# A change to a kernel

A Trainium2 kernel in raw Bass. Each change is traced through the code before it is run; then its result is given, and at the end why.

## The inputs

From the reference program:

~~~python
kernel_name = 'mk_metaformer_d2_conv_nchw256_r2_0f2673'
~~~

The reference program's inputs, by name, type and shape:

~~~text
x: float32 [2, 128, 48, 48]
L0_conv_qkv_w: float32 [384]
L0_conv_qkv_b: float32 [384]
L0_conv_out_w: float32 [128, 128]
L0_conv_pos_table: float32 [225, 8]
L0_ffn_router_w: float32 [8, 128]
L0_ffn_w1: float32 [8, 128, 128]
L0_ffn_b1: float32 [8, 128]
L0_ffn_w2: float32 [8, 128, 128]
L0_ffn_b2: float32 [8, 128]
L1_conv_W1: float32 [1, 1, 9, 1, 1]
L1_conv_W2: float32 [32, 1, 9, 9]
L1_conv_conv1_w: float32 [32, 128]
L1_conv_conv1_b: float32 [32]
L1_conv_conv2_w: float32 [128, 32]
L1_conv_conv2_b: float32 [128]
L1_conv_gn1_g: float32 [32]
L1_conv_gn1_b: float32 [32]
L1_conv_gnm_g: float32 [32]
L1_conv_gnm_b: float32 [32]
L1_conv_gn2_g: float32 [128]
L1_conv_gn2_b: float32 [128]
L1_ffn_gate_w: float32 [128, 16]
L1_ffn_gate_b: float32 [16]
L1_ffn_w1: float32 [16, 128, 256]
L1_ffn_w2: float32 [16, 128, 256]
L1_ffn_w3: float32 [16, 256, 128]
~~~

## The kernel

This version passes the check below. Parts that the changes do not touch are left out, as marked.

~~~python
import concourse.bass as bass
from concourse import mybir
from contextlib import ExitStack
def metaformer_program(nc, x_tok, params, consts, pos_bias, out_wT, conv1_wT, conv2_wT, w2_rows, w1_conv,
                       router_wT, gate_wT, gate_b, moe0_w1, moe0_w2, moe0_b1, moe0_b2, moe1_w12, moe1_w3, pad_rows, out):
    fp32 = mybir.dt.float32
    i32 = mybir.dt.int32
    ALU = mybir.AluOpType
    ACT = mybir.ActivationFunctionType
    AX = mybir.AxisListType.X
    ds = bass.ds
    P = 128
    NB = 2
    IMG = 48
    NT = IMG * IMG
    TT = NT // P
# ... lines 17 to 25 left out
    NG = TT // TG
    EX = (8, 16)
    RING = 4
    GW = 1
    BITS = 4
    J = -(-((2 * NT + (P - 1) * EX[1]) // P) // RING) * RING
    WORDS = J // RING
    EMAX = max(EX)
    DG = TG * P
    DN = NB * NG * EX[0]
    DLAG, DRING = 4, 5
    ROWS = EX[0] * TG
    XR = P + 2
    YRING = 2 * TT // RING
# ... lines 40 to 45 left out
    with ctx:
        def sb(name, shape, dt=fp32):
            return ctx.enter_context(nc.sbuf_tensor(name, shape, dt))
        def S(name):
            if name not in names:
                names[name] = ctx.enter_context(nc.semaphore(name))
            return names[name]
        banks = [ctx.enter_context(nc.psum_tensor(f"bank{i}", [P, 512], fp32)) for i in range(8)]
# ... lines 54 to 57 left out
        XT = [sb(f"residual{b}", [P, TT, P]) for b in range(NB)]
# ... lines 59 to 69 left out
        W3 = sb("w3", [P, EX[1], 2, P])
# ... lines 71 to 75 left out
        CM = [sb(f"chan_major{b}", [P, NT]) for b in range(NB)]
# ... lines 77 to 80 left out
        YR = [gath[:, k * P:(k + 1) * P] for k in range(YRING * RING)]
# ... lines 82 to 88 left out
        TOEP = sb("toeplitz", [P, KA * KX, P])
        CON = sb("consts", [P, 5 * P + HEADS // 2 + 2 + 32 + 7 * 32 + EMAX + J + TT + RING + TT])
        IDN, TRI, ONE, G2, G8 = (CON[:, k * P:(k + 1) * P] for k in range(5))
# ... lines 92 to 117 left out
        RT = sb("route", [P, 6, EMAX * TT])
        RS = sb("route_small", [P, 8, EMAX])
# ... lines 120 to 122 left out
        EPK = [sb(f"experts_of_tiles{b}", [P, WORDS], i32) for b in range(NB)]
# ... lines 124 to 128 left out
        GSLOT = [sb(f"gate_of_slot{b}", [P, J]) for b in range(NB)]
# ... lines 130 to 135 left out
        XTS, SG, HID = carve(2, P), carve(2, 256), carve(4, 256)
        W12S = [CM[0][:, k * 512:(k + 1) * 512].rearrange("p (a c) -> p a c", c=P) for k in range(RING)]
# ... lines 138 to 141 left out
        o = EX[1] * 512
        HB = [big[:, o + k * DG:o + (k + 1) * DG] for k in range(DRING)]
        XG = [big[:, o + h * RING * XR:o + (h + 1) * RING * XR].rearrange("p (r c) -> p r c", c=XR) for h in range(2)]
        XS = [XG[h][:, r, 0:P] for h in range(2) for r in range(RING)]
        YL = [[a[:, k * 6 * P:(k + 1) * 6 * P] for a in pair for k in range(NG // 2)]
              for pair in (QY, [t[:, :, :].rearrange("p t c -> p (t c)") for t in TNR])]
        GST = sb("gn_stats", [P, 6, 6])
        GVB = [sb(f"gn_values{b}", [P, 12]) for b in range(NB)]
        def of_step(a, wy, hf):
            return a[:, :].rearrange("p (r w h q) -> p r w h q", w=HW_, h=2, q=Q)[:, wy, :, hf, :]
        def attend(step, n):
            def at(k):
                b, s = divmod(n - k, STEPS)
                return (n - k, b, s // 2) if 0 <= b < NB else None
            step(n % 2, at)
        block = ctx.enter_context(nc.Block())
        def groups(kind, *where):
            return [(kind, *where, g) for g in range(NG)]
        def every(start, step, pieces):
            return [(start + int(k * step), piece) for k, piece in enumerate(pieces)]
        def taps(b, first, last):
            return [("XT", b, m, min(m + 3, last)) for m in range(first, last, 3)]
        def normed(*ln):
            return [("LN", *ln), ("SQ", *ln), ("LV", *ln), *groups("LT", *ln)]
        def choice(l, b, first, last):
            return [("RC", l, b, k) for k in range(first, last)]
        def routing(l, b):
            return [*normed("LR", l, b), *groups("RT", l, b), ("LG", l, b), ("RC", l, b, 0), ("RE", l, b)]
        def beside(kind, first, last, pieces):
            marks = {}
            for n, piece in pieces:
                marks.setdefault(n, []).append(piece)
            assert all(first <= n < last for n in marks)
# ... lines 175 to 180 stand in the diff
        order += [*groups("LNA", 0), *[("KE", 0, g) for g in KEYS_FIRST + QUERIES_FIRST], *[("QE", 0, g) for g in QUERIES_FIRST + KEYS_FIRST]]
        order += [("EDGE", 0), *groups("ST", 1), ("LN", "LNA", 1), ("SQ", "LNA", 1), ("LV", "LNA", 1)]
        order += beside("A", 0, shared + 8, [
            *every(0, 1, groups("LT", "LNA", 1)), *every(4, 3, groups("LNA", 1)), *every(4, 3, groups("KE", 1)), (20, ("EDGE", 1)),
            *every(12, 4, groups("YA", 0)), *every(13, 4, groups("YS", 0)),
            (34, ("LN", "LR", 0, 0)), (34, ("SQ", "LR", 0, 0)), (35, ("LV", "LR", 0, 0)), *every(36, 1, groups("LT", "LR", 0, 0)),
            *every(37, 1.5, groups("RT", 0, 0)), (46, ("LG", 0, 0)), (47, ("RC", 0, 0, 0)), (47, ("RE", 0, 0)), *every(48, 1, choice(0, 0, 1, 6)),
            (53, ("RX", 0)), *every(36, 4, groups("YA", 1)[:5]), *every(37, 4, groups("YS", 1)[:5])])
        order += [("TO",), ("YA", 1, NG - 1), ("YS", 1, NG - 1), ("LN", "LR", 0, 1)]
        order += beside("D", 0, half + DLAG, [
            (3, ("SQ", "LR", 0, 1)), (3, ("LV", "LR", 0, 1)), *every(5, 2, groups("LT", "LR", 0, 1)), *every(7, 2, groups("RT", 0, 1)),
            *every(2, 4, groups("AN", "LR", 0, 0)), (19, ("LG", 0, 1)), (20, ("RC", 0, 1, 0)), (21, ("RE", 0, 1)), *every(22, 1, choice(0, 1, 1, 6)),
# ... lines 193 to 212 stand in the diff
        t_banks = []
        for n, inside in enumerate(in_attention):
            t_banks.append(n if n < NG else 0 if inside else 1 - t_banks[-1])
        t_turn = [t_banks[NG:n].count(k) for n, k in enumerate(t_banks)]
# ... lines 217 to 224 stand in the diff
            k = on_act(*ph)
            eng.wait_ge(S("ln_done_act" if k else "ln_done_dve"), lt_of[k].index(ph) + 1)
        def ln_wait_all(eng, *ln):
            for k in (False, True):
                mine = [g for g in range(NG) if on_act(*ln, g) == k]
                if mine:
                    ln_wait(eng, *ln, mine[-1])
# ... lines 232 to 242 left out
        def t_wait_all_read(eng, *ph):
            last = [group_no[(*ph, g)] for g in range(NG)]
            for k in sorted({t_banks[n] for n in last}):
                t_wait_read(eng, max(n for n in last if t_banks[n] == k))
        def t_read(ins, n):
            ins.then_inc(S(f"t_read{t_banks[n]}"), 1)
        def normed_group(pe, *ph):
            kind, *where, b, g = ph
            ln_wait(pe, *normed_by[kind], *where, b, g)
            pe_group(pe, group_no[ph], [TN[b][:, g * TG + k, :] for k in range(TG)])
        def pe_group(pe, n, srcs):
            t_wait_bank(pe, n)
            for k, a in enumerate(srcs):
                ins = nc.tensor.transpose(t_bank(n)[:, k * P:(k + 1) * P], a, IDN)
# ... lines 257 to 264 stand in the diff
        def through_buffer(h):
# ... lines 266 to 268 left out
        def y_rows_out(eng, b):
            last = b * (J // RING) + J // RING - 1
            for k in range(YRING):
                eng.wait_ge(S(f"y_sent{k}"), 16 * RING * ((last - k) // YRING + 1))
        def run(**phases):
            for name, *where in order:
                if name in phases:
                    phases[name](*where)
        def tile_groups(eng, b, step, lag, experts=True):
            E = EX[1]
            words = EPK[b]
            held = eng.alloc_register(name=f"word_before_{eng.engine.name}{b}") if experts else None
            top = 2 ** (BITS * RING) - 1
            word = {}
            def group(q, h, w, first=False, last=False):
                word["before"] = eng.snap(held, min_val=0, max_val=top) if experts and not first else None
                def load():
                    if experts and not last:
                        word["now"] = eng.value_load(words[0:1, ds(w, 1)], min_val=0, max_val=top)
                for r in range(RING if not last else lag):
                    def expert(k):
                        slot = r - k
                        bits = word["now"] if slot >= 0 else word["before"]
                        shift = BITS * (slot % RING)
                        return (bits >> shift) & (E - 1) if shift else bits & (E - 1)
                    step(q * RING + r, r, h, expert, load)
                if experts and not last:
                    eng.reg_mov(held, word["now"])
            n = J // RING
            turns = (n - 2) // 2
            group(0, 0, 0, first=True)
            group(1, 1, 1)
            with eng.Fori(1, turns + 1) as turn:
                for h in range(2):
                    group(turn * 2 + h, h, turn * 2 + h)
# ... lines 304 to 309 stand in the diff
                width = TG if b == 0 else TT
                for t in range(0, TT, width):
                    sp.dma_start(XT[b][:, t:t + width, :], x_tok[b][:, t:t + width, :]).then_inc(S(f"x_in{b}{t // width}"), 16)
# ... lines 313 to 344 left out
            def values(n):
                b, s = divmod(n, STEPS)
                row, hf = divmod(s, 2)
# ... lines 348 to 362 left out
            def combine_rows(b):
# ... lines 364 to 367 left out
                sp.dma_start(CMT[b][0:ROWS, :, :], comb_dram[b].rearrange("(g r) p -> r g p", r=ROWS)).then_inc(S(f"comb_rows{b}"), 16)
            def gates(k):
                b, q = divmod(k, 2 * NG)
                if k >= 3:
                    sp.wait_ge(S("gated"), 4 * (k - 2))
                rows = comb_dram[b][q * 4 * TG:(q + 1) * 4 * TG, :].rearrange("r p -> (r p)")
                sp.dma_start(GB_[k % 3].rearrange("p e n -> p (e n)"), rows.unsqueeze(0).broadcast_to([P, 4 * DG])).then_inc(S(f"gates{k % 3}"), 16)
# ... lines 375 to 380 stand in the diff
                    sp.wait_ge(S("tails_read"), max(q - 1, 0) + b * (J // RING))
                sp.dma_start(XG[q % 2], xs[q]).then_inc(S(f"xs_in{q % 2}"), 16)
            def returned_rows(b):
                y_rows_out(sp, b)
                for k in range(NB if b == 0 else 0):
                    t_wait_all_read(sp, "XZ", k)
# ... lines 387 to 425 left out
            sp.wait_ge(S("out_stored"), 16 * NB * NG)
        @block.gpsimd
        def _(pool):
            nc.gpsimd.memset(HP[0][:, :, :], 0.0).then_inc(S("pad_zero"), 1)
            nc.gpsimd.memset(PTB, 0.0).then_inc(S("pt_zero"), 1)
            def toeplitz():
                pool.wait_ge(S("consts_in"), 64)
                for b in range(NB):
                    nc.gpsimd.tensor_scalar(TNR[b][:, :, P], HOME, 1.0, None, ALU.mult).then_inc(S("homes_set"), 1)
                    nc.gpsimd.tensor_scalar(NEXT[b][:, :, 0], HOME, float(TG), None, ALU.add).then_inc(S("homes_set"), 1)
# ... lines 436 to 448 left out
                    nc.gpsimd.tensor_tensor(blk, blk, BAND[32 * r:32 * r + 32, :], ALU.add).then_inc(S("toeplitz"), 1)
# ... lines 450 to 460 left out
            def shift(n):
# ... lines 462 to 473 left out
            def att(hf, at):
# ... lines 475 to 481 left out
                if at(-2):
                    queries(*at(-2))
            def add_normed(*ph):
                *ln, g = ph
# ... lines 486 to 491 stand in the diff
                    pool.wait_ge(S("gelu"), n + 1)
                    if n % 4 == 0:
                        pool.wait_ge(S(f"gates{k % 3}"), 16 * (k // 3 + 1))
                    nc.gpsimd.tensor_tensor(HB[n % DRING], HB[n % DRING], GB_[k % 3][:, n % 4, :], ALU.mult).then_inc(S("gated"), 1)
            def pad(b):
                if b == 1:
                    pool.wait_ge(S("y_used"), DN)
                    nc.gpsimd.memset(HP[1][:, :, :], 0.0).then_inc(S("pad_zero"), 1)
            def scatter(b):
# ... lines 501 to 510 left out
                for h in range(2):
                    part = slice(h * half, (h + 1) * half)
                    pool.wait_ge(S(f"first_sent{b}{h}"), 16 * half)
                    nc.gpsimd.tensor_scalar(TNR[b][:, part, P:XR], NEXT[b][:, part, :], 1.0, None, ALU.mult).then_inc(S("second_tails"), 1)
# ... lines 515 to 529 stand in the diff
                hf = n % 2
                if n == STEPS:
                    t_wait_all_read(pe, "LNA", b)
# ... lines 533 to 571 left out
            def att(hf, at):
# ... lines 573 to 582 left out
            def attended(b, g):
                pe.wait_ge(S("attn_y"), b * NW + 2 * g + 2)
                pe_group(pe, group_no[("YA", b, g)], [QY[b][:, (g * TG + k) * P:(g * TG + k + 1) * P] for k in range(TG)])
            def logits(l, b):
                E, n = EX[l], group_no[("LG", l, b)]
# ... lines 588 to 594 left out
            def comb_rows(b):
# ... lines 596 to 601 left out
            def dense(n):
# ... lines 603 to 614 left out
                def ym(n):
# ... lines 616 to 629 left out
                    ins.then_inc(S("y_used"), 1)
                if n < DN:
                    hid(n)
                if n >= DLAG:
                    ym(n - DLAG)
# ... lines 635 to 670 stand in the diff
                    ok = lambda k: not isinstance(j, int) or 0 <= j - k < J
                    if ok(0):
                        tx(j, r, h)
                    if ok(2):
                        hid(j - 2, (r + 2) % RING)
                    if r == 0:
# ... lines 677 to 683 stand in the diff
                    pe.wait_ge(S("gn_read"), n)
                pe.wait_ge(S("gn_in"), n + 1)
                nc.tensor.matmul(gn_cols((name, b)), mat, GVB[b][:, 0:2], start=True, stop=True).then_inc(S("gn_sum"), 1)
            def conv1(b):
                t_wait_all_read(pe, "XG", b)
                if b == 0:
                    pe.wait_ge(S("o_out"), NB * STEPS)
                else:
                    pe.wait_ge(S("gelu"), DN)
# ... lines 693 to 698 left out
            def taps(b, first, last):
                if first == 0:
                    pe.wait_ge(S("hp_ready"), b + 1)
                    if b == 0:
                        pe.wait_ge(S("toeplitz"), 4)
                    else:
                        pe.wait_ge(S("y_read"), NB * NG)
                for m in range(first, last):
                    hh, n = divmod(m, KA * KX)
                    a, kx = divmod(n, KX)
                    ins = nc.tensor.matmul(banks[TAP[b][hh]][:, 0:HALF], TOEP[:, n, :],
                                           HP[b][:, hh * NW // 2 + a:hh * NW // 2 + a + NW // 2, kx:kx + IMG],
                                           start=(n == 0), stop=(n == KA * KX - 1))
                if last == 2 * KA * KX:
                    ins.then_inc(S("conv2"), 1)
            def conv2(b, n):
# ... lines 715 to 722 left out
                nc.tensor.matmul(banks[UP[b][n % k]][:, 0:HALF], C2W[32 * r:32 * r + 32, :], HC[b][32 * r:32 * r + 32, hh, :],
                                 start=True, stop=True).then_inc(S("up"), 1)
            def conv_sum(b, g):
# ... lines 726 to 736 stand in the diff
                *ln, g = ph
                ln, b = tuple(ln), ln[-1]
                if not on_act(*ph):
                    return
                lv = ln_set(ln)
                act.wait_ge(S("ln_coef"), lns.index(ln) + 1)
# ... lines 743 to 751 left out
            def lna(b, g):
# ... lines 753 to 789 left out
            def att(hf, at):
# ... lines 791 to 798 left out
            def logit_exp(l, b):
# ... lines 800 to 803 left out
                nc.scalar.activation(RT[:, 1, 0:TT * EX[l]], RT[:, 0, 0:TT * EX[l]], ACT.Exp).then_inc(S("logit_exp"), 1)
            def dense(n):
                if n < DN:
                    act.wait_ge(S("h_full"), n + 1)
                    if n >= DRING:
                        act.wait_ge(S("y_used"), n - DRING + 1)
                    e = n % EX[0]
                    nc.scalar.activation(HB[n % DRING], banks[HBANK[n % 2]][:, 0:DG], ACT.Gelu, bias=B1C[:, e:e + 1]).then_inc(S("gelu"), 1)
            def moe(b):
                def xt(j, r):
# ... lines 814 to 825 stand in the diff
                    if r == 0:
# ... lines 827 to 842 stand in the diff
                    nc.scalar.dma_start(out[b, :, g * TG:(g + 1) * TG, :], XT[b][:, g * TG:(g + 1) * TG, :]).then_inc(S("out_stored"), 16)
            def gn_coef(name, b):
                act.wait_ge(S("gn_coef"), gns.index((name, b)) + 1)
                return {"bias": GVB[b][:, 8:9], "scale": GVB[b][:, 7:8]}
            def conv1(b):
                act.wait_ge(S("conv1"), b + 1)
                if b == 1:
                    act.wait_ge(S("y_used"), DN)
# ... lines 851 to 864 left out
            def conv2(b, n):
# ... lines 866 to 868 left out
                nc.scalar.activation(cm[:, hh * NW * NW // 2:(hh + 1) * NW * NW // 2, r, :],
                                     banks[UP[b][n % len(UP[b])]][:, 0:HALF].rearrange("p (n x) -> p n x", x=WS),
                                     ACT.Identity, bias=C2B).then_inc(S("up_out"), 1)
# ... lines 872 to 875 left out
            def route_a(l, b, g):
                if l == 1:
# ... lines 878 to 884 stand in the diff
            chain = [0]
            def link(ins):
                chain[0] += 1
                ins.then_inc(S("dve_chain"), 1)
                dve.wait_ge(S("dve_chain"), chain[0])
            tt, ts = nc.vector.tensor_tensor, nc.vector.tensor_scalar
# ... lines 891 to 895 left out
            def layer_norm(*ph):
                b, eps = ph[-1], 1e-5 if ph[0] == "LR" else 1e-6
                n, lv = lns.index(ph), ln_set(ph)
                if n >= 2:
                    ln_wait_all(dve, *lns[n - 2])
# ... lines 901 to 905 left out
                link(tt(lv[:, 1, :], lv[:, 1, :], lv[:, 1, :], ALU.mult))
                link(nc.vector.scalar_tensor_tensor(lv[:, 3, :], lv[:, 1, :], float(P // 4), lv[:, 2, :], ALU.mult, ALU.add))
# ... lines 908 to 915 stand in the diff
                b, lv = ln[-1], ln_set(tuple(ln))
                if on_act(*ph):
# ... lines 918 to 921 left out
            def prepare():
# ... lines 923 to 928 left out
            def first_stats(b, g):
                dve.wait_ge(S(f"x_in{b}{0 if b else g}"), 16)
                tile_stats(b, g)
            def keys(b, g):
# ... lines 933 to 944 left out
            def edges(k):
# ... lines 946 to 955 left out
            def top(n):
# ... lines 957 to 971 left out
            def att(hf, at):
# ... lines 973 to 980 left out
            def attended(b, g):
                add_group(group_no[("YA", b, g)], b, g)
            def attended_stats(b, g):
                t_wait_read(dve, group_no[("YA", b, g)])
                tile_stats(b, g)
            def route_views(l):
                E = EX[l]
                return (lambda k: RT[:, k, 0:TT * E].rearrange("p (t e) -> p t e", e=E), [RV[:, k, :] for k in range(4)],
                        lambda v: v.unsqueeze(2).broadcast_to([P, TT, E]), lambda v: v.unsqueeze(1).broadcast_to([P, TT, E]))
            def choose(l, b, piece):
                E, n = EX[l], l * NB + b
                c = TT * E
                row, v, over_e, over_t = route_views(l)
# ... lines 994 to 1038 left out
            def comb_rows(b):
# ... lines 1040 to 1046 left out
            def dense(n):
# ... lines 1048 to 1061 left out
            def slots(b):
                l, E = 1, EX[1]
                c = TT * E
                row, v, over_e, over_t = route_views(l)
                dve.wait_ge(S("prefix"), b + 1)
                tot = RT[:, 0, 0:c].rearrange("p (e t) -> p e t", t=TT)
# ... lines 1068 to 1074 stand in the diff
                cnt, nt, st, en = (RS[:, k, 0:E] for k in range(4))
                nc.vector.tensor_copy(cnt, run_[:, :, TT - 1])
# ... lines 1077 to 1079 left out
                link(nc.vector.tensor_reduce(nt, tmp, AX, ALU.add))
                link(nc.vector.tensor_tensor_scan(en, ONE[:, 0:E], nt, 0.0, ALU.mult, ALU.add))
# ... lines 1082 to 1088 stand in the diff
                    ins = nc.vector.tensor_copy(POS[b][:, k, :], v[2])
# ... lines 1090 to 1095 stand in the diff
                    link(tt(ej, en.unsqueeze(1).broadcast_to([P, jh, E]), JI[:, hh * jh:(hh + 1) * jh].unsqueeze(2).broadcast_to([P, jh, E]), ALU.is_le))
                    link(nc.vector.tensor_reduce(RT[:, 1, hh * jh:(hh + 1) * jh], ej, AX, ALU.add))
                link(nc.vector.tensor_scalar_min(RT[:, 1, 0:J], RT[:, 1, 0:J], float(E - 1)))
                er = RT[:, 1, 0:J].rearrange("p (g r) -> p g r", r=RING)
# ... lines 1100 to 1106 stand in the diff
                    nc.vector.tensor_copy(W12S[r].rearrange("p a c -> p (a c)"),
                                          W12[:, ds(e, 1), :].rearrange("p a c -> p (a c)")).then_inc(S("w12_copied"), 1)
                def first(j, r):
# ... lines 1110 to 1116 stand in the diff
                    nc.vector.tensor_copy(GSLOT[b][:, ds(j, RING)], XG[h][:, :, P + 1]).then_inc(S("tails_read"), 1)
                def step(j, r, h, expert, load):
                    ok = lambda k: not isinstance(j, int) or 0 <= j - k < J
                    if r == 0:
                        load()
                    if ok(0):
                        weights(j, r, expert(0))
                        if r == RING - 1:
# ... lines 1125 to 1140 stand in the diff
                    ins = nc.vector.bn_stats(GST[:, k, :], a)
                link(ins)
# ... lines 1143 to 1145 left out
                tt(gv[:, 1:2], gv[:, 4:5], gv[:, 3:4], ALU.add).then_inc(S("gn_in"), 1)
                dve.wait_ge(S("gn_sum"), n + 1)
                nc.vector.tensor_copy(gv[:, 2:4], gn_cols(ph)).then_inc(S("gn_read"), 1)
# ... lines 1149 to 1162 stand in the diff
            def conv1(b):
                dve.wait_ge(S("hc_ready"), 2 * (b + 1))
                gn(("XC", b), [HC[b][:, hh, :] for hh in range(2)], N1G, N1B)
            def conv_mid(b):
                dve.wait_ge(S("conv2"), b + 1)
                dve.wait_ge(S("hp_ready"), b + 1)
                gn(("XM", b), [banks[TAP[b][hh]][:, 0:HALF] for hh in range(2)], NMG, NMB)
            def conv2(b):
# ... lines 1171 to 1173 left out
            def conv_sum(b, g):
                if g == 0:
                    dve.wait_ge(S(f"normed_added{b}"), 2 * NG)
                add_group(group_no[("XZ", b, g)], b, g)
                t_wait_read(dve, group_no[("XZ", b, g)])
# ... lines 1179 to 1185 stand in the diff
    P, E, J, TT = 128, 16, 52, 18
    p = np.arange(P)
# ... lines 1188 to 1197 left out
def kernel(**inputs):
# ... lines 1199 to 1203 left out
    P = 128
# ... lines 1205 to 1211 left out
    index = ((qi - 4 * ky - ty + 7) * 15 + (qj - 4 * kx - tx + 7)).reshape(16, 64)
# ... lines 1213 to 1245 left out
~~~

## The check

Each version is built for the chip and then run in the instruction-level simulator with its race detector on. The run must end, and the outputs must be finite and agree with the reference within bounds. A version can fail by a data race, a semaphore race, a deadlock, NaN or inf, wrong values, a read of memory that it has not written, or a refusal by the build. The simulator fills memory that was never written with NaN and refuses most reads of bytes that still belong to an earlier tile.

## Change 1, to the kernel above

~~~diff
--- before.py
+++ after.py
@@ -175,6 +175,8 @@
             for n in range(first, last):
                 yield (kind, n)
                 yield from marks.get(n, ())
+        def tiles(first, last):
+            return [("MT", t) for t in range(first, last)]
         half, shared = DN // 2, NB * STEPS
         KEYS_FIRST, QUERIES_FIRST = [0, 2, 4], [1, 3, 5]
         order = [*groups("ST", 0), ("LN", "LNA", 0), ("SQ", "LNA", 0), ("PRE",), ("LV", "LNA", 0), *groups("LT", "LNA", 0)]
@@ -193,20 +195,26 @@
             (33, ("RX", 1)), *every(28, 4, groups("AN", "LR", 0, 1))])
         order += [("LN", "XL", 0)]
         order += beside("D", half + DLAG, DN + DLAG, [
-            (52, ("SQ", "XL", 0)), (52, ("LV", "XL", 0)), *every(53, 1, groups("LT", "XL", 0)), *every(54, 1, groups("XG", 0)),
-            *every(56, 2, groups("AN", "XL", 0)), (61, ("XC", 0)), (62, ("XCE", 0)), (62, ("GN", "XC", 0)), (65, ("GS", "XC", 0)), (67, ("GQ", "XC", 0)),
-            (69, ("XCH", 0)), *every(71, 1, taps(0, 0, 54)), (89, ("GN", "XM", 0)), (91, ("GS", "XM", 0)), (93, ("GQ", "XM", 0)), (95, ("XMH", 0)),
-            *every(96, 1, [("XU", 0, n) for n in range(4)])])
-        order += [*normed("XL", 1), *[("XU", 0, n) for n in range(4, 8)], ("GN", "XU", 0), *groups("XG", 1), ("GS", "XU", 0), ("GQ", "XU", 0),
-                  ("XC", 1), ("XCE", 1), ("GN", "XC", 1), ("GS", "XC", 1), ("GQ", "XC", 1), ("XCH", 1), *groups("XUH", 0),
-                  *taps(1, 0, 9), *groups("XZ", 0), *groups("AN", "XL", 1), *taps(1, 9, 24), *routing(1, 0), *taps(1, 24, 54),
-                  *choice(1, 0, 1, 6), ("GN", "XM", 1), ("GS", "XM", 1), ("RP", 0), ("GQ", "XM", 1), ("XMH", 1), ("RS", 0),
-                  *[("XU", 1, n) for n in range(8)], ("GN", "XU", 1), ("GS", "XU", 1), ("GQ", "XU", 1), *groups("XUH", 1), *groups("XZ", 1),
-                  *routing(1, 1), *choice(1, 1, 1, 6), ("RP", 1), ("RS", 1),
-                  *[("M", b) for b in range(NB)], *[("F", b) for b in range(NB)]]
+            (52, ("PW", "XL", 0)), (52, ("LV", "XL", 0)), *every(53, .5, groups("LT", "XL", 0)), *every(54, .5, groups("XG", 0)),
+            *every(57, 2, groups("AN", "XL", 0)), (58, ("XC", 0)), (59, ("XCE", 0)), (59, ("GN", "XC", 0)), (61, ("GS", "XC", 0)), (62, ("PG", "XC", 0)),
+            (64, ("XCH", 0)), *every(65, 1 / 6, taps(0, 0, 54)), (68, ("GN", "XM", 0)), (70, ("GS", "XM", 0)), (71, ("PG", "XM", 0)), (73, ("XMH", 0)),
+            *every(74, 1 / 3, [("XU", 0, n) for n in range(8)]), (77, ("GN", "XU", 0)), (80, ("GS", "XU", 0)), (81, ("PG", "XU", 0)),
+            *every(83, .5, groups("XUH", 0)), *every(84, .5, groups("XZ", 0)), (89, ("LN", "LR", 1, 0)), (90, ("PW", "LR", 1, 0)),
+            (90, ("LV", "LR", 1, 0)), *every(92, .5, groups("LT", "LR", 1, 0)), *every(93, .5, groups("RT", 1, 0)), (96, ("LG", 1, 0)),
+            (97, ("RC", 1, 0, 0)), (97, ("RE", 1, 0)), (98, ("RC", 1, 0, 1))])
+        order += [*normed("XL", 1), *groups("XG", 1), ("RC", 1, 0, 2), ("XC", 1), ("XCE", 1), ("RC", 1, 0, 3), ("RC", 1, 0, 4), ("RP", 0),
+                  ("GN", "XC", 1), ("GS", "XC", 1), ("XCH", 1), *groups("AN", "XL", 1), ("RS", 0), *taps(1, 0, 54), ("RJ", 0),
+                  ("GN", "XM", 1), ("GS", "XM", 1), ("XMH", 1), *[("XU", 1, n) for n in range(8)],
+                  ("GN", "XU", 1), ("GS", "XU", 1)]
+        MID_TILES = 13
+        order += [*groups("XUH", 1), *groups("XZ", 1), *normed("LR", 1, 1), *groups("RT", 1, 1), ("LG", 1, 1), ("RC", 1, 1, 0), ("RE", 1, 1), *choice(1, 1, 1, 2),
+                  *tiles(0, 3), ("RC", 1, 1, 2), *tiles(3, 6), ("RC", 1, 1, 3), *tiles(6, 10), ("RC", 1, 1, 4), *tiles(10, 13)]
+        order += [("RP", 1), ("RS", 1), ("RJ", 1), *tiles(MID_TILES, J + 4), ("M", 1), *[("F", b) for b in range(NB)]]
         group_no = {ph: k for k, ph in enumerate(ph for ph in order if ph[0] in ("LNA", "YA", "RT", "LG", "RX", "XG", "XZ"))}
         lns = [ph[1:] for ph in order if ph[0] == "LN"]
         gns = [ph[1:] for ph in order if ph[0] == "GN"]
+        def n_of_root(ph):
+            return [g for g in gns if g[1] == 0].index(ph)
         normed_by = {"LNA": ("LNA",), "XG": ("XL",), "RT": ("LR",)}
         first_a, last_a = order.index(("A", 0)), order.index(("A", shared + 7))
         in_attention = [first_a < order.index(ph) < last_a for ph in group_no]
@@ -217,8 +225,9 @@
         behind_attention = max(n for n, inside in enumerate(in_attention) if inside) + 1
         def on_act(*ph):
             *ln, g = ph
-            return ln[0] in ("LNA", "LR", "XL") and not (g % 2 == 0 and tuple(ln) in (("LNA", 0), ("LNA", 1), ("XL", 1), ("LR", 1, 0), ("LR", 1, 1)))
+            return ln[0] in ("LNA", "LR", "XL") and not (g % 2 == 0 and tuple(ln) in (("LNA", 0), ("LNA", 1), ("XL", 0), ("XL", 1), ("LR", 1, 0), ("LR", 1, 1)))
         lt_of = {k: [ph[1:] for ph in order if ph[0] == "LT" and on_act(*ph[1:]) == k] for k in (False, True)}
+        ROOT_BY_POOL = (("XL", 0), ("LR", 1, 0))
         def ln_set(ln):
             return LNV[lns.index(ln) % 2]
         def ln_wait(eng, *ph):
@@ -257,8 +266,10 @@
             ins.then_inc(S("t_full"), 1)
         C1 = ((6, 7), (2, 3))
         TAP = ((6, 7), (4, 5))
-        UP = ((6, 7), (4, 5, 3, 2))
+        UP = ((6, 7), (4, 5))
         HBANK, YBANK = (2, 3), (4, 5)
+        PREFIX = ((6, 7), (4, 5))
+        HID_BANK, ROW_BANK = (6, 7), (2, 3)
         def gn_cols(ph):
             name, b = ph
             return banks[{"XC": C1, "XM": TAP, "XU": UP}[name][b][0]][:, DG:DG + 2]
@@ -304,6 +315,22 @@
             for q in range(2 * turns + 2, n):
                 group(q, q % 2, q)
             group(n, n % 2, None, last=True)
+        def tile_steps(eng, step):
+            E, words, top = EX[1], EPK[0], 2 ** (BITS * RING) - 1
+            word = {}
+            def at(t):
+                q, r = divmod(t, RING)
+                if r == 0:
+                    word["before"] = word.get("now")
+                def load():
+                    if q < J // RING:
+                        word["now"] = eng.value_load(words[0:1, ds(q, 1)], min_val=0, max_val=top)
+                def expert(k):
+                    bits = word["now"] if r >= k else word["before"]
+                    shift = BITS * ((r - k) % RING)
+                    return (bits >> shift) & (E - 1) if shift else bits & (E - 1)
+                step(t, r, q % 2, expert, load)
+            return at
         @block.sync
         def _(sp):
             for b in range(NB):
@@ -375,6 +402,7 @@
             def sorted_rows(b, q):
                 xs = xs_dram[b].rearrange("(q r p) c -> q p r c", p=P, r=RING)
                 if q == 0:
+                    sp.wait_ge(S("y_used"), DN)
                     sp.wait_ge(S(f"scattered{b}"), 16 * TT)
                 if q >= 2 or b:
                     sp.wait_ge(S("x_transposed"), RING * max(q - 1, 0) + b * J)
@@ -486,6 +514,14 @@
                 b, tiles = ln[-1], slice(g * TG, (g + 1) * TG)
                 ln_wait(pool, *ph)
                 nc.gpsimd.tensor_tensor(XT[b][:, tiles, :], XT[b][:, tiles, :], TN[b][:, tiles, :], ALU.add).then_inc(S(f"normed_added{b}"), 1)
+            def ln_root(*ph):
+                lv = ln_set(ph)
+                pool.wait_ge(S("ln_var"), lns.index(ph) + 1)
+                nc.gpsimd.tensor_scalar(lv[:, 5, :], lv[:, 3, :], -0.5, None, ALU.pow).then_inc(S("ln_root"), 1)
+            def gn_root(name, b):
+                gv = GVB[b]
+                pool.wait_ge(S("gn_var"), n_of_root((name, b)) + 1)
+                nc.gpsimd.tensor_scalar(gv[:, 9:10], gv[:, 5:6], -0.5, None, ALU.pow).then_inc(S("gn_root"), 1)
             def dense(n):
                 if n < DN:
                     k = n // 4
@@ -515,15 +551,16 @@
                     pool.wait_ge(S("second_tails"), 2 * b + h + 1)
                     for t in range(h * half, (h + 1) * half):
                         rows(1, t, f"scattered{b}")
-            def send_back(b):
-                for j in range(J):
+            def send_back(b, j):
+                if 0 <= j < J:
                     k = ring_turn(b, j // RING)[1]
                     if j % RING == 0:
                         pool.wait_ge(S("tails_read"), b * (J // RING) + j // RING + 1)
                     pool.wait_ge(S("y_ready"), b * J + j + 1)
                     nc.gpsimd.indirect_dma_start(yt_dram[b], bass.IndirectOffsetOnAxis(ap=HOMES[b][:, j:j + 1], axis=0),
                                                  YR[k * RING + j % RING], None).then_inc(S(f"y_sent{k}"), 16)
-            run(A=lambda n: attend(att, n), TO=toeplitz, AN=add_normed, D=dense, XC=pad, RS=scatter, M=send_back)
+            run(A=lambda n: attend(att, n), TO=toeplitz, AN=add_normed, D=dense, XC=pad, RS=scatter, PW=ln_root, PG=gn_root,
+                MT=lambda t: send_back(0, t - 4), M=lambda b: [send_back(b, j) for j in range(J)])
         @block.tensor
         def _(pe):
             def scores(n, b, row):
@@ -635,36 +672,29 @@
             def route_b(b):
                 E = EX[1]
                 pe.wait_ge(S("chosen"), b + 1)
-                nc.tensor.matmul(banks[6][:, 0:TT * E], TRI, RT[:, 5, 0:TT * E], start=True, stop=True)
-                nc.tensor.matmul(banks[7][:, 0:TT * E], ONE, RT[:, 5, 0:TT * E], start=True, stop=True).then_inc(S("prefix"), 1)
-            def moe(b):
-                if b == 0:
-                    pe.wait_ge(S("moe1_in"), 16 * (1 + EX[1] // 2))
-                    for k in range(NB):
-                        t_wait_all_read(pe, "RT", 1, k)
-                pe.wait_ge(S(f"experts{b}"), 1)
+                nc.tensor.matmul(banks[PREFIX[b][0]][:, 0:TT * E], TRI, RT[:, 5, 0:TT * E], start=True, stop=True)
+                nc.tensor.matmul(banks[PREFIX[b][1]][:, 0:TT * E], ONE, RT[:, 5, 0:TT * E], start=True, stop=True).then_inc(S("prefix"), 1)
+            def tile_step(b):
                 def tx(j, r, h):
                     if r == 0:
                         pe.wait_ge(S(f"xs_in{h}"), (j - RING * h) * (16 // (2 * RING)) + 16 * (1 + b * through_buffer(h)))
                     if not isinstance(j, int) or b or j >= 2:
                         pe.wait_ge(S("xt_out"), j - 1 + b * J)
-                    nc.tensor.transpose(banks[r % 2][:, 0:P], XS[h * RING + r], IDN).then_inc(S("x_transposed"), 1)
+                    nc.tensor.transpose(banks[ROW_BANK[r % 2]][:, 0:P], XS[h * RING + r], IDN).then_inc(S("x_transposed"), 1)
                 def hid(j, r):
                     pe.wait_ge(S("xt_out"), j + 1 + b * J)
                     pe.wait_ge(S("w12_copied"), j + 1 + b * J)
                     if not isinstance(j, int) or b or j >= 2:
                         pe.wait_ge(S("hid1"), j - 1 + b * J)
                     for a in range(4):
-                        ins = nc.tensor.matmul(banks[2 + r % 2][:, a * P:(a + 1) * P], W12S[r][:, a, :], XTS[r][:, :], start=True, stop=True)
+                        ins = nc.tensor.matmul(banks[HID_BANK[r % 2]][:, a * P:(a + 1) * P], W12S[r][:, a, :], XTS[r][:, :], start=True, stop=True)
                     ins.then_inc(S("h_full1"), 1)
                 def ym(j, r, e):
-                    if isinstance(j, int) and j == 0 and b == 0:
-                        pe.wait_ge(S("routed1"), 1)
                     pe.wait_ge(S("hid1"), j + 1 + b * J)
                     if not isinstance(j, int) or b or j >= 2:
                         pe.wait_ge(S("y_ready"), j - 1 + b * J)
                     for a in range(2):
-                        ins = nc.tensor.matmul(banks[6 + r % 2][:, 0:P], HID[r][:, a * P:(a + 1) * P], W3[:, ds(e, 1), a, :],
+                        ins = nc.tensor.matmul(banks[ROW_BANK[r % 2]][:, 2 * P:3 * P], HID[r][:, a * P:(a + 1) * P], W3[:, ds(e, 1), a, :],
                                                start=(a == 0), stop=(a == 1))
                     ins.then_inc(S("y_full1"), 1)
                 def step(j, r, h, expert, load):
@@ -677,7 +707,17 @@
                         load()
                     if ok(4):
                         ym(j - 4, r, expert(4))
-                tile_groups(pe, b, step, 4)
+                return step
+            first_tiles = tile_steps(pe, tile_step(0))
+            def first_moe(t):
+                if t == 0:
+                    pe.wait_ge(S("moe1_in"), 16 * (1 + EX[1] // 2))
+                    pe.wait_ge(S("hp_ready"), NB)
+                    pe.wait_ge(S("experts0"), 1)
+                first_tiles(t)
+            def moe(b):
+                pe.wait_ge(S(f"experts{b}"), 1)
+                tile_groups(pe, b, tile_step(b), 4)
             def group_stats(name, b):
                 n, mat = gns.index((name, b)), G8 if name == "XU" else G2
                 if n:
@@ -726,11 +766,12 @@
                 pe.wait_ge(S("z3_ready"), b * NG + g + 1)
                 pe_group(pe, group_no[("XZ", b, g)], [QY[b][:, (g * TG + k) * P:(g * TG + k + 1) * P] for k in range(TG)])
             run(LNA=lambda *w: normed_group(pe, "LNA", *w), A=lambda n: attend(att, n), YA=attended, RT=lambda *w: normed_group(pe, "RT", *w), LG=logits, RX=comb_rows,
-                D=dense, RP=route_b, M=moe, XG=lambda *w: normed_group(pe, "XG", *w), XC=conv1, XT=taps, GS=group_stats, XU=conv2, XZ=conv_sum)
+                D=dense, RP=route_b, M=moe, MT=first_moe, XG=lambda *w: normed_group(pe, "XG", *w), XC=conv1, XT=taps, GS=group_stats, XU=conv2, XZ=conv_sum)
         @block.scalar
         def _(act):
             def sqrt_of(*ph):
                 act.wait_ge(S("ln_var"), lns.index(ph) + 1)
+                assert ph not in ROOT_BY_POOL
                 lv = ln_set(ph)
                 nc.scalar.activation(lv[:, 4, :], lv[:, 3, :], ACT.Sqrt).then_inc(S("ln_std"), 1)
             def normalize(*ph):
@@ -814,12 +855,12 @@
                     act.wait_ge(S("x_transposed"), j + 1 + b * J)
                     if not isinstance(j, int) or b or j >= RING:
                         act.wait_ge(S("h_full1"), j + 1 - RING + b * J)
-                    nc.scalar.activation(XTS[r][:, :], banks[r % 2][:, 0:P], ACT.Copy).then_inc(S("xt_out"), 1)
+                    nc.scalar.activation(XTS[r][:, :], banks[ROW_BANK[r % 2]][:, 0:P], ACT.Copy).then_inc(S("xt_out"), 1)
                 def nonlin(j, r):
                     act.wait_ge(S("h_full1"), j + 1 + b * J)
                     if not isinstance(j, int) or b or j >= 2:
                         act.wait_ge(S("hid1"), j - 1 + b * J)
-                    nc.scalar.activation(SG[r % 2][:, :], banks[2 + r % 2][:, 0:256], ACT.Silu).then_inc(S("silu"), 1)
+                    nc.scalar.activation(SG[r % 2][:, :], banks[HID_BANK[r % 2]][:, 0:256], ACT.Silu).then_inc(S("silu"), 1)
                 def tail(j, r):
                     turn, k = ring_turn(b, j // RING)
                     act.wait_ge(S("y_full1"), j + 1 + b * J)
@@ -827,16 +868,20 @@
                         act.wait_ge(S("tails_read"), b * (J // RING) + j // RING + 1)
                         if turn:
                             act.wait_ge(S(f"y_sent{k}"), 16 * RING * turn)
-                    nc.scalar.activation(YR[k * RING + r], banks[6 + r % 2][:, 0:P], ACT.Identity, scale=GSLOT[b][:, j:j + 1]).then_inc(S("y_ready"), 1)
-                if b == 0:
-                    act.wait_ge(S("gated"), DN)
-                for j in range(J + 4):
+                    nc.scalar.activation(YR[k * RING + r], banks[ROW_BANK[r % 2]][:, 2 * P:3 * P], ACT.Identity, scale=GSLOT[b][:, j:j + 1]).then_inc(S("y_ready"), 1)
+                def step(j):
+                    if b == 0 and j == 0:
+                        act.wait_ge(S("gated"), DN)
                     if j < J:
                         xt(j, j % RING)
                     if 0 <= j - 2 < J:
                         nonlin(j - 2, (j - 2) % RING)
                     if j >= 4:
                         tail(j - 4, j % RING)
+                return step
+            def second_moe(b):
+                for j in range(J + 4):
+                    moe(b)(j)
             def store(b):
                 for g in range(NG):
                     act.wait_ge(S("out_ready"), b * NG + g + 1)
@@ -878,7 +923,7 @@
                     act.wait_ge(S("z3_ready"), (b + 1) * NG)
                 evac(CM[b], "RT", l, b, g)
             nc.scalar.preload_act_table(ACT.Sqrt)
-            run(SQ=sqrt_of, LT=normalize, QE=lna, A=lambda n: attend(att, n), RT=route_a, RE=logit_exp, D=dense, M=moe,
+            run(SQ=sqrt_of, LT=normalize, QE=lna, A=lambda n: attend(att, n), RT=route_a, RE=logit_exp, D=dense, M=second_moe, MT=moe(0),
                 XG=lambda b, g: evac(QY[b], "XG", b, g), XCE=conv1, XCH=conv_padded, XMH=conv_mid, XU=conv2, XUH=conv_out, F=store)
         @block.vector
         def _(dve):
@@ -908,8 +953,11 @@
                 ts(lv[:, 3, :], lv[:, 3, :], 1.0 / P, eps, ALU.mult, ALU.add).then_inc(S("ln_var"), 1)
             def coefficients(*ph):
                 lv = ln_set(ph)
-                dve.wait_ge(S("ln_std"), lns.index(ph) + 1)
-                link(nc.vector.reciprocal(lv[:, 5, :], lv[:, 4, :]))
+                if ph in ROOT_BY_POOL:
+                    dve.wait_ge(S("ln_root"), ROOT_BY_POOL.index(ph) + 1)
+                else:
+                    dve.wait_ge(S("ln_std"), [ln for ln in lns if ln not in ROOT_BY_POOL].index(ph) + 1)
+                    link(nc.vector.reciprocal(lv[:, 5, :], lv[:, 4, :]))
                 nc.vector.scalar_tensor_tensor(lv[:, 6, :], lv[:, 0, :], -1.0, lv[:, 5, :], ALU.mult, ALU.mult).then_inc(S("ln_coef"), 1)
             def normalize(*ph):
                 *ln, g = ph
@@ -1068,7 +1116,7 @@
                 one = RT[:, 1, 0:c].rearrange("p (e t) -> p e t", t=TT)
                 nc.vector.memset(RT[:, 1, 0:c], 1.0).then_inc(S("dve_chain"), 1)
                 chain[0] += 1
-                link(nc.vector.tensor_copy(tot, banks[7][:, 0:c].rearrange("p (t e) -> p e t", e=E)))
+                link(nc.vector.tensor_copy(tot, banks[PREFIX[b][1]][:, 0:c].rearrange("p (t e) -> p e t", e=E)))
                 link(nc.vector.memset(one[:, :, 0:1], 0.0))
                 link(nc.vector.tensor_tensor_scan(RT[:, 4, 0:c], RT[:, 1, 0:c], RT[:, 0, 0:c], 0.0, ALU.mult, ALU.add))
                 run_ = RT[:, 4, 0:c].rearrange("p (e t) -> p e t", t=TT)
@@ -1082,7 +1130,7 @@
                 link(tt(st, en, nt, ALU.subtract))
                 link(nc.vector.scalar_tensor_tensor(RT[:, 4, 0:c].rearrange("p (t e) -> p e t", e=E), st.unsqueeze(2).broadcast_to([P, E, TT]),
                                                     float(P), tot, ALU.mult, ALU.add))
-                link(tt(row(4), row(4), banks[6][:, 0:c].rearrange("p (t e) -> p t e", e=E), ALU.add))
+                link(tt(row(4), row(4), banks[PREFIX[b][0]][:, 0:c].rearrange("p (t e) -> p t e", e=E), ALU.add))
                 for k in range(2):
                     link(tt(row(0), row(2 + k), row(4), ALU.mult))
                     link(nc.vector.tensor_reduce(v[2], row(0), AX, ALU.add))
@@ -1090,6 +1138,8 @@
                     if k == 0:
                         link(ins)
                 ins.then_inc(S(f"routed{b}"), 1)
+            def tile_experts(b):
+                E, en = EX[1], RS[:, 3, 0:EX[1]]
                 jh = J // 2
                 ej = EJ[:, 0:E * jh].rearrange("p (j e) -> p j e", e=E)
                 for hh in range(2):
@@ -1100,7 +1150,7 @@
                 link(tt(er, er, POW.unsqueeze(1).broadcast_to([P, WORDS, RING]), ALU.mult))
                 link(nc.vector.tensor_reduce(RV4[:, 0:WORDS], er, AX, ALU.add))
                 nc.vector.tensor_copy(EPK[b][:, :], RV4[:, 0:WORDS]).then_inc(S(f"experts{b}"), 1)
-            def moe(b):
+            def tile_step(b):
                 def weights(j, r, e):
                     if not isinstance(j, int) or b or j >= RING:
                         dve.wait_ge(S("h_full1"), j + 1 - RING + b * J)
@@ -1110,7 +1160,7 @@
                     dve.wait_ge(S("silu"), j + 1 + b * J)
                     if not isinstance(j, int) or b or j >= RING:
                         dve.wait_ge(S("y_full1"), j + 1 - RING + b * J)
-                    tt(HID[r][:, :], SG[r % 2][:, :], banks[2 + r % 2][:, 256:512], ALU.mult).then_inc(S("hid1"), 1)
+                    tt(HID[r][:, :], SG[r % 2][:, :], banks[HID_BANK[r % 2]][:, 256:512], ALU.mult).then_inc(S("hid1"), 1)
                 def tails(j, h):
                     dve.wait_ge(S(f"xs_in{h}"), (j - RING * h) * (16 // (2 * RING)) + 16 * (1 + b * through_buffer(h)))
                     nc.vector.tensor_copy(HOMES[b][:, ds(j, RING)], XG[h][:, :, P])
@@ -1125,16 +1175,31 @@
                             tails(j - r, h)
                     if ok(2):
                         first(j - 2, (r + 2) % RING)
-                if b == 0:
+                return step
+            first_tiles = tile_steps(dve, tile_step(0))
+            def first_moe(t):
+                if t == 0:
                     dve.wait_ge(S("moe1_in"), 16 * (1 + EX[1] // 2))
+                    dve.wait_ge(S("experts0"), 1)
+                first_tiles(t)
+            def moe(b):
                 dve.wait_ge(S(f"experts{b}"), 1)
-                tile_groups(dve, b, step, 4)
+                tile_groups(dve, b, tile_step(b), 4)
             def combine(b):
                 for g in range(NG):
                     xt = XT[b][:, g * TG:(g + 1) * TG, :].rearrange("p t c -> p (t c)")
                     dve.wait_ge(S(f"y_back{b}{g}"), 16)
                     link(tt(xt, xt, YL[b][g][:, 0:DG], ALU.add))
                     tt(xt, xt, YL[b][g][:, DG:2 * DG], ALU.add).then_inc(S("out_ready"), 1)
+            def newton(gv):
+                v, y, t = gv[:, 5:6], gv[:, 9:10], gv[:, 6:7]
+                link(ts(v, v, 1e-5, None, ALU.add))
+                link(ts(y.bitcast(i32), v.bitcast(i32), 1, None, ALU.logical_shift_right))
+                link(ts(y.bitcast(i32), y.bitcast(i32), -1.0, float(0x5f3759df), ALU.mult, ALU.add))
+                for _ in range(4):
+                    link(nc.vector.scalar_tensor_tensor(t, y, y, v, ALU.mult, ALU.mult))
+                    link(ts(t, t, -0.5, 1.5, ALU.mult, ALU.add))
+                    link(tt(y, y, t, ALU.mult))
             def gn(ph, chunks, gamma, beta):
                 gv, n = GVB[ph[1]], gns.index(ph)
                 for k, a in enumerate(chunks):
@@ -1149,14 +1214,11 @@
                 dve.wait_ge(S("gn_read"), n + 1)
                 link(tt(gv[:, 4:5], gv[:, 2:3], gv[:, 2:3], ALU.mult))
                 link(tt(gv[:, 5:6], gv[:, 3:4], gv[:, 4:5], ALU.subtract))
-                link(ts(gv[:, 5:6], gv[:, 5:6], 1e-5, None, ALU.add))
-                gi = gv[:, 9:10].bitcast(i32)
-                link(ts(gi, gv[:, 5:6].bitcast(i32), 1, None, ALU.logical_shift_right))
-                link(ts(gi, gi, -1.0, float(0x5f3759df), ALU.mult, ALU.add))
-                for _ in range(3):
-                    link(nc.vector.scalar_tensor_tensor(gv[:, 6:7], gv[:, 9:10], gv[:, 9:10], gv[:, 5:6], ALU.mult, ALU.mult))
-                    link(ts(gv[:, 6:7], gv[:, 6:7], -0.5, 1.5, ALU.mult, ALU.add))
-                    link(tt(gv[:, 9:10], gv[:, 9:10], gv[:, 6:7], ALU.mult))
+                if ph[1] == 0:
+                    ts(gv[:, 5:6], gv[:, 5:6], 1e-5, None, ALU.add).then_inc(S("gn_var"), 1)
+                    dve.wait_ge(S("gn_root"), n_of_root(ph) + 1)
+                else:
+                    newton(gv)
                 link(tt(gv[:, 7:8], gv[:, 9:10], gamma, ALU.mult))
                 link(tt(gv[:, 10:11], gv[:, 2:3], gv[:, 7:8], ALU.mult))
                 tt(gv[:, 8:9], beta, gv[:, 10:11], ALU.subtract).then_inc(S("gn_coef"), 1)
@@ -1179,7 +1241,7 @@
                 tile_stats(b, g)
             def group_norm(name, b):
                 {"XC": conv1, "XM": conv_mid, "XU": conv2}[name](b)
-            run(PRE=prepare, ST=first_stats, LN=layer_norm, LV=coefficients, LT=normalize, KE=keys, EDGE=edges, A=lambda n: attend(att, n), YA=attended, YS=attended_stats, RC=choose, RX=comb_rows, D=dense, RS=slots, M=moe,
+            run(PRE=prepare, ST=first_stats, LN=layer_norm, LV=coefficients, LT=normalize, KE=keys, EDGE=edges, A=lambda n: attend(att, n), YA=attended, YS=attended_stats, RC=choose, RX=comb_rows, D=dense, RS=slots, RJ=tile_experts, M=moe, MT=first_moe,
                 GN=group_norm, XZ=conv_sum, F=combine)
 def constants():
     import numpy as np
~~~

### Trace

1. The diff, in order.
 - `tiles` names phase MT. The order moves the rest of image 0's convolution and the first part of its layer-1 routing into the dense loop, drops ("M", 0), and splits image 0's 56 MT steps around image 1's routing.
 - Layer-1 choice pieces stop at 4, and phases PW, PG and RJ are added.
 - `on_act` gains ("XL", 0). `ROOT_BY_POOL` sends two roots to GpSimd.
 - Banks: UP[1] becomes (4,5), PREFIX is (6,7)/(4,5), HID_BANK is (6,7), and ROW_BANK is (2,3) for both x and y rows.
 - `tile_steps` is an unrolled form of `tile_groups`. `sorted_rows` waits for y_used.
 - `ln_root`, `gn_root` and semaphores ln_root, gn_var and gn_root are added. `send_back` becomes per tile.
 - PE, ACT and DVE get MT steps. The waits on "RT" reads and routed1 go away, and hp_ready >= NB comes in.
 - `tile_experts` is split off `slots`. `newton` serves image 1 with four rounds.

2. Layer-norm roots. DVE increments ln_var, the pool waits `lns.index(ph) + 1`, writes lv[:,5] and increments ln_root. Phase ("XL",0) waits for 1 and ("LR",1,0) for 2, in the order PW runs. The ACT path counts only the norms outside ROOT_BY_POOL, and SQ is issued only for those, so ln_std has matching indices. The input lv[:,3] already contains eps. Both operands are SBUF fp32, which GpSimd may access. This closes.

3. Group-norm roots. The image 0 list is XC, XM, XU, so the waits are 1, 2, 3. GN XC is at 59, GS at 61 and PG at 62: DVE stops in GN until PE has done D 60 and D 61. Could PE need DVE there? With DLAG 4 it works on tiles 56 and 57, the start of output group 7, whose bank was last used by group 5 and was passed over long before. GN XU at 77 with GS at 80 touches tiles 73 to 76, inside group 9. The unprinted body of `dense` could add a wait, but the visible indices show no cycle.

4. `tile_steps`. At t=0, before is None, and k=4 is not used because `ok(4)` is false. At t=4, before is word 0 and now is word 1; `expert(4)` at r=0 takes before with shift 0, tile 0. At t=52, q=13 equals J // RING, load does nothing and before is word 12; t=52..55 give tiles 48..51. DVE's `expert(0)` takes now after its load. This is correct.

5. Bank ownership before tile 0. Banks 6 and 7 held PREFIX[0], read by DVE in `slots(0)` before experts0; PE waits for experts0. Banks 2 and 3 held C1[1], read before hp_ready reaches 2. The dropped waits covered banks 0 and 1, which the tiles no longer use, and PREFIX on 6 and 7 for image 1, which is now 4 and 5. Bank ownership at the start closes.

6. Progress of the tile pipeline. At step t, PE does tx(t), hid(t-2), ym(t-4); ACT does xt(t), nonlin(t-2), tail(t-4); DVE does weights(t), first(t-2). At t=6, hid(4) needs w12_copied >= 5, which DVE gave at step 4. ym(2) needs hid1 >= 3, given at DVE step 4. tail(2) needs y_full1 >= 3. The pool sends tile t-4 at MT t. Wrap of the nine-group Y ring comes at tile 36, after image 1's scatter has been issued. No cycle is visible.

7. Can the two users of a ROW_BANK meet? The writes are `nc.tensor.transpose(banks[ROW_BANK[r % 2]][:, 0:P], ...)` and the y matmul into `banks[ROW_BANK[r % 2]][:, 2 * P:3 * P]`. ACT reads both. Bytes 0..511 and 1024..1535 of each partition do not overlap, so no value is overwritten. The zero-region clear of `start=(a == 0)` hits only finished transpose data, and a transpose falls before or after a y pair, never between its two matmuls. The data is sound.

8. The bank itself. Take j=8, bank 2. PE issues tx(8), which lets ACT start xt(8), a read of bank 2. PE then goes to hid(6), which waits xt_out >= 7, h's w12_copied >= 7 and hid1 >= 5; next ym(4) waits hid1 >= 5 and y_ready >= 3. None asks for xt_out >= 9. So ym(4) may write bank 2 while xt(8) reads it.

9. The other direction. tx(8) waits xt_out >= 7, that is xt(6). On ACT tail(2) comes after xt(6) in step 6 and reads bank 2, columns 256:384. Before tx(8), PE's last y_ready wait is ym(3)'s, >= 2, which covers tails 0 and 1 only. So tx(8) and tail(2) are unordered too, on the same bank and all four quadrants. The same holds in image 1, with b*J added.

10. Does disjointness of columns excuse it? The Trainium skill's PSUM page says that a TensorE write and a ScalarE access in one bank × quadrant raise PSUM_COLLISION even at disjoint columns, and that guarding must be by bank rather than address. The removed layout had transposes in 0/1, hidden in 2/3 and y in 6/7, so it never let these two meet.

11. Remaining places. `RS[:,3]` survives from RS to RJ: only XT and no DVE phase lies between for image 0, and for image 1 they are adjacent. Choice piece 5 for layer 1, and the carve and EJ storage, are in left-out lines and decide nothing here.

12. Weighing. Counts, word decoding and root semaphores hold. The sharing of banks 2 and 3 between PE writes and ACT reads has no ordering in either direction and is open from the first overlapping tiles. The forecast is a bank conflict reported as a data race. The doubt is whether the detector counts disjoint bytes of one bank, since the values themselves would come out right.

Verdict before the run: it fails with a data race (chance of passing: 45 in 100).

### Result

The version was refused by the build.

~~~text
AssertionError: tensor_scalar on nc.gpsimd: op0=pow and op1=bypass must each be one of bypass, add, subtract, mult, max, min, is_equal, is_gt, is_ge, is_le, is_lt, the Pool engine's TENSOR_SCALAR op set (neuron-cc: NCC_IXCG966 "Instruction engine check failed (Pool)"; a bit-vector op pair is a Vector-engine-only form there, NCC_IBIR766). not_equal and the bit-vector ops run on nc.vector.tensor_scalar; divide, pow, mod and abs_max on neither engine's tensor_scalar
  line 455, in metaformer_program: @block.gpsimd
  line 562, in _: run(A=lambda n: attend(att, n), TO=toeplitz, AN=add_normed, D=dense, XC=pad, RS=scatter, PW=ln_root, PG=gn_root,
  line 287, in run: phases[name](*where)
  line 520, in ln_root: nc.gpsimd.tensor_scalar(lv[:, 5, :], lv[:, 3, :], -0.5, None, ALU.pow).then_inc(S("ln_root"), 1)
~~~

## Trying a fix

The build refuses `ln_root`'s `tensor_scalar` on GpSimd: op0 is `pow`, outside the Pool engine's set, which holds add and mult. Step 2 checked memory and dtype but not the operation. `gn_root`, added by the same change, has the same slip. The message also bars pow on `nc.vector.tensor_scalar`, and of the two engines' `tensor_scalar` only that one runs bit operations. A repair must supply an inverse root from legal operations: the vector engine forms the shifted seed before its `ln_var` or `gn_var` increment, and GpSimd runs three Newton rounds of mult and add, each waiting for the last. The roots thus stay on GpSimd and off ScalarE. The refusal came before the tile pipeline was built; the unordered use of `ROW_BANK` in steps 8 to 10 remains, so two PE waits order it too.

~~~diff
--- before.py
+++ after.py
@@ -515,12 +515,26 @@
                 ln_wait(pool, *ph)
                 nc.gpsimd.tensor_tensor(XT[b][:, tiles, :], XT[b][:, tiles, :], TN[b][:, tiles, :], ALU.add).then_inc(S(f"normed_added{b}"), 1)
+            root_links = [0]
+            def root(v, y, t):
+                def root_link(ins):
+                    root_links[0] += 1
+                    ins.then_inc(S("root_chain"), 1)
+                    pool.wait_ge(S("root_chain"), root_links[0])
+                for k in range(3):
+                    root_link(nc.gpsimd.tensor_tensor(t, y, y, ALU.mult))
+                    root_link(nc.gpsimd.tensor_tensor(t, t, v, ALU.mult))
+                    root_link(nc.gpsimd.tensor_scalar(t, t, -0.5, 1.5, ALU.mult, ALU.add))
+                    ins = nc.gpsimd.tensor_tensor(y, y, t, ALU.mult)
+                    if k < 2:
+                        root_link(ins)
+                return ins
             def ln_root(*ph):
                 lv = ln_set(ph)
                 pool.wait_ge(S("ln_var"), lns.index(ph) + 1)
-                nc.gpsimd.tensor_scalar(lv[:, 5, :], lv[:, 3, :], -0.5, None, ALU.pow).then_inc(S("ln_root"), 1)
+                root(lv[:, 3, :], lv[:, 5, :], lv[:, 4, :]).then_inc(S("ln_root"), 1)
             def gn_root(name, b):
                 gv = GVB[b]
                 pool.wait_ge(S("gn_var"), n_of_root((name, b)) + 1)
-                nc.gpsimd.tensor_scalar(gv[:, 9:10], gv[:, 5:6], -0.5, None, ALU.pow).then_inc(S("gn_root"), 1)
+                root(gv[:, 5:6], gv[:, 9:10], gv[:, 6:7]).then_inc(S("gn_root"), 1)
             def dense(n):
                 if n < DN:
@@ -681,4 +695,6 @@
                     if not isinstance(j, int) or b or j >= 2:
                         pe.wait_ge(S("xt_out"), j - 1 + b * J)
+                    if not isinstance(j, int) or b or j >= 6:
+                        pe.wait_ge(S("y_ready"), j - 5 + b * J)
                     nc.tensor.transpose(banks[ROW_BANK[r % 2]][:, 0:P], XS[h * RING + r], IDN).then_inc(S("x_transposed"), 1)
                 def hid(j, r):
@@ -691,4 +707,5 @@
                     ins.then_inc(S("h_full1"), 1)
                 def ym(j, r, e):
+                    pe.wait_ge(S("xt_out"), (min(j + 5, J) if isinstance(j, int) else j + 5) + b * J)
                     pe.wait_ge(S("hid1"), j + 1 + b * J)
                     if not isinstance(j, int) or b or j >= 2:
@@ -951,5 +968,9 @@
                 link(tt(lv[:, 1, :], lv[:, 1, :], lv[:, 1, :], ALU.mult))
                 link(nc.vector.scalar_tensor_tensor(lv[:, 3, :], lv[:, 1, :], float(P // 4), lv[:, 2, :], ALU.mult, ALU.add))
-                ts(lv[:, 3, :], lv[:, 3, :], 1.0 / P, eps, ALU.mult, ALU.add).then_inc(S("ln_var"), 1)
+                ins = ts(lv[:, 3, :], lv[:, 3, :], 1.0 / P, eps, ALU.mult, ALU.add)
+                if ph in ROOT_BY_POOL:
+                    link(ins)
+                    ins = seed(lv[:, 3, :], lv[:, 5, :])
+                ins.then_inc(S("ln_var"), 1)
             def coefficients(*ph):
                 lv = ln_set(ph)
@@ -1192,9 +1213,11 @@
                     link(tt(xt, xt, YL[b][g][:, 0:DG], ALU.add))
                     tt(xt, xt, YL[b][g][:, DG:2 * DG], ALU.add).then_inc(S("out_ready"), 1)
+            def seed(v, y):
+                link(ts(y.bitcast(i32), v.bitcast(i32), 1, None, ALU.logical_shift_right))
+                return ts(y.bitcast(i32), y.bitcast(i32), -1.0, float(0x5f3759df), ALU.mult, ALU.add)
             def newton(gv):
                 v, y, t = gv[:, 5:6], gv[:, 9:10], gv[:, 6:7]
                 link(ts(v, v, 1e-5, None, ALU.add))
-                link(ts(y.bitcast(i32), v.bitcast(i32), 1, None, ALU.logical_shift_right))
-                link(ts(y.bitcast(i32), y.bitcast(i32), -1.0, float(0x5f3759df), ALU.mult, ALU.add))
+                link(seed(v, y))
                 for _ in range(4):
                     link(nc.vector.scalar_tensor_tensor(t, y, y, v, ALU.mult, ALU.mult))
@@ -1216,5 +1239,6 @@
                 link(tt(gv[:, 5:6], gv[:, 3:4], gv[:, 4:5], ALU.subtract))
                 if ph[1] == 0:
-                    ts(gv[:, 5:6], gv[:, 5:6], 1e-5, None, ALU.add).then_inc(S("gn_var"), 1)
+                    link(ts(gv[:, 5:6], gv[:, 5:6], 1e-5, None, ALU.add))
+                    seed(gv[:, 5:6], gv[:, 9:10]).then_inc(S("gn_var"), 1)
                     dve.wait_ge(S("gn_root"), n_of_root(ph) + 1)
                 else:
~~~

Every operation left on GpSimd is in the printed set, and rows 4 and 5 of the layer-norm set are free for scratch and seed. Counts of `ln_var`, `gn_var` and the root semaphores stay at one per norm. In the tile pipeline, `tx(j)` waits for `tail(j-6)` and `ym(j-4)` for `xt(j)`; both come without a cycle. The risks are one more semaphore, and a fault in the tensor, scalar or vector blocks, which the refusal kept from being built. Chance of passing: 52 in 100.

The patched version failed with a data race.

~~~text
PsumBankConflict: PSUM bank conflict (core 0): PE WRITE(bank2) and the earlier Activation READ(bank2) both use PSUM bank 2, partitions 0-31, and nothing orders them: the earlier instruction is Activation instruction #649 and engine PE is only synchronized with Activation instructions through #648. Two engines may not access one 2048-byte PSUM bank within the same 32-partition quadrant at the same time, reads included and whether or not their bytes overlap (here partitions 0-127 on Activation and 0-127 on PE): the bank is one single-ported RAM per partition and the hardware does not arbitrate. On trn2 the NEFF runs to completion and NRT reports TRAINIUM_NC_ERROR_TYPE_PSUM_COLLISION (NRT_EXEC_COMPLETED_WITH_ERR, code 1004), a colliding read can return corrupted data and a colliding Activation or DVE write is mostly dropped; measured for every pairing of a PE write, an Activation read or write and a DVE read or write in one block, clean across quadrants and across banks. Order the two with a semaphore wait, or put them on different banks. (neuron-cc's scheduler fences such pairs, in a p
~~~

### A second try, on top of the first

The run shows the refusal gone: the roots now build. The message is the bank hazard of steps 8 to 10, which the first patch closed inside an image but not at the change of image. `tx(0)` of image 1 waits `y_ready` >= 0 - 5 + 52 = 47, yet the last reader of bank 2 in image 0 is `tail(50)`, counted at 51. The strongest earlier wait is that of `ym(51)`, 50, which covers `tail(49)`. ScalarE's next instruction is `tail(50)`, which fits #648 known and #649 unordered; reading the two numbers so is likely, as the message names no line and is cut at its end. Subtracting five carries the count back into image 0, whose tiles do not continue into image 1. A repair must wait for all 52 tails there.

~~~diff
--- before.py
+++ after.py
@@ -696,5 +696,5 @@
                         pe.wait_ge(S("xt_out"), j - 1 + b * J)
                     if not isinstance(j, int) or b or j >= 6:
-                        pe.wait_ge(S("y_ready"), j - 5 + b * J)
+                        pe.wait_ge(S("y_ready"), (max(j - 5, 0) if isinstance(j, int) else j - 5) + b * J)
                     nc.tensor.transpose(banks[ROW_BANK[r % 2]][:, 0:P], XS[h * RING + r], IDN).then_inc(S("x_transposed"), 1)
                 def hid(j, r):
~~~

For image 1 the first six transposes now wait for `y_ready` >= 52, so every image 0 tail has read banks 2 and 3; from tile 6 on the count is 53 and up, as before. All image 0 tails can finish without image 1, so no cycle arises. In the rolled loop the tile number is at least 8 and needs no clamp. What remains is the risk of a later fault in the return of rows or in left-out lines. Chance of passing: 77 in 100.

The patched version passed the check.

The passing run, which was not on a chip, confirms that both faults are gone. The hunks of the first try were not tested apart from one another; the one line of the second try is all that differs between the last two runs. That rows 4 and 5 of the layer-norm set are free rests in part on left-out lines. "A repair must wait for all 52 tails there" is too strong: `tx(0)` needs 51, `tx(1)` 52. The first try said that two PE waits order the sharing of the banks; that was false at the start of image 1, where `tx(0)` and `tx(1)` stayed unordered with the last tails of image 0. The last patch cures the fault; the vector engine now forms the root seeds.

## Why change 1 failed

The deciding rule comes from the build's own message: the Pool engine's `tensor_scalar` takes only a listed set of operations, and the power is outside it. Before the change no root ran on GpSimd: layer norms used ScalarE's `ACT.Sqrt` and the vector engine's reciprocal, group norms a shifted seed and Newton rounds on the vector engine.

The run of the first try showed a second fault. A PE write and a ScalarE read of one PSUM bank and quadrant need an order even where their bytes are disjoint, as the PSUM rule of step 10 says, and the lag from `tx(j)` back to `tail(j-6)` is right only inside one image, because PE has issued every y matmul of image 0 before `tx(0)` of image 1. Separate banks for transposes and y rows had kept these two kinds of access apart.

On a chip. The build refuses this version, so no program exists and nothing reaches a chip.

The trace in hindsight. Step 2 went wrong. It closed the new pool instruction on memory and dtype and assumed that `ALU.pow` is legal in GpSimd's `tensor_scalar`. Step 3 examined only the timing of `gn_root` and passed over the same operation. It also miscounts slightly: between GN XU at 77 and GS at 80, PE has still to do D 78 to D 80, which are tiles 74 to 76 and not 73 to 76; they lie in group 9 either way. It also stops its count at GS, though DVE stays in GN until `gn_root`, which PG places behind GpSimd's D 62 and so behind the `gelu` of tile 62. The other GpSimd `tensor_scalar` calls printed use only `ALU.mult` and `ALU.add`, which was a cue to check the new operation, though no proof.

Step 12 ranked the bank conflict first, while the refusal comes on every build. The counts in steps 8 and 9 hold, and the first try's run settles the doubt of step 12: the detector does count disjoint bytes of one bank. What it reported was the change of image: the last patch alters only the counts of tiles 0 to 4 of image 1, and the run then passes. Steps 7 and 12 call the values right because the bytes are disjoint, which does not follow: the message says that a colliding read can return corrupted data. Step 9 carried its count to image 1 with `b*J` added but did not look at the join, where the last tails of image 0 meet the first transposes of image 1. The patched version orders that too.

To carry over. When a change adds a GpSimd `tensor_scalar`, check its ALU operations against the set allowed for that engine and that instruction form, as well as its memory and dtype. When two engines access the same quadrant of one PSUM bank, order the accesses even where their bytes differ, and recount each lagged wait where one image gives way to the next.
